# A change to a kernel

A Trainium2 kernel in raw Bass for eight cores. Each change is traced through the code before it is run; then its result is given, and at the end why.

## The inputs

From the reference program:

~~~python
kernel_name = 'mk_seq_postln_d2_jaxref_r8_f47f8d'
~~~

The reference program's inputs, by name, type and shape, before any split over the cores:

~~~text
L0_attn_x: float32 [4, 512, 256]
L0_attn_q_a_w: float32 [256, 192]
L0_attn_q_a_ln_w: float32 [192]
L0_attn_q_b_w: float32 [192, 3072]
L0_attn_kv_a_w: float32 [256, 128]
L0_attn_kv_a_ln_w: float32 [64]
L0_attn_kv_b_w: float32 [64, 4096]
L0_attn_o_w: float32 [2048, 256]
L0_ffn_gate_w: int32 [1024, 256]
L0_ffn_gate_scale: float32 [1024]
L0_ffn_up_w: int32 [1024, 256]
L0_ffn_up_scale: float32 [1024]
L0_ffn_down_w: int32 [256, 1024]
L0_ffn_down_scale: float32 [256]
L1_attn_w_qkv: float32 [256, 768]
L1_attn_w_out: float32 [256, 256]
L1_ffn_up_kernel: float32 [256, 1024]
L1_ffn_up_bias: float32 [1024]
L1_ffn_down_kernel: float32 [1024, 256]
L1_ffn_down_bias: float32 [256]
~~~

## The kernel

This version passes the check below. Parts that the changes do not touch are left out, as marked.

~~~python
from contextlib import ExitStack
import numpy as np
import concourse.bass as bass
from concourse import mybir
F32 = mybir.dt.float32
BF16 = mybir.dt.bfloat16
F32R = mybir.dt.float32r
U32 = mybir.dt.uint32
ALU = mybir.AluOpType
ACT = mybir.ActivationFunctionType
AX = mybir.AxisListType
P = 128
NCORES = 8
B, T, D = 4, 512, 256
SHARE = NCORES // B
TT = T // P
KD = D // P
H = 16
NP = H // 2
LN_EPS, RMS_EPS = 1e-5, 1e-6
NOPE, ROPE, VH, LAT, QL = 128, 64, 128, 64, 192
QH = NOPE + ROPE
QA = QL + LAT + ROPE
QREST = QL - P
SCALE0 = QH ** -0.5
STEPS = ((0, 1), (2,), (3,))
QOFF = (0, P, 0, 0)
PT_ROW = (TT - 1) * P
# ... lines 29 to 34 stand in the diff
KI = I // P
ZERO = 128.0
HD = D // H
OWN = P // SHARE
TO = T // SHARE
TOT = TO // P
HALF = T // 2
ROWS = 32
HG = P // ROWS
NG = H // HG
KEYS = tuple(2 * P * (t + 1) for t in range(TOT))
SPAN = tuple(TO - OWN * j for j in range(TT))
ST_AT = ((0, 0), (0, SPAN[0]), (1, 0), (1, SPAN[2]))
# ... lines 48 to 50 left out
PT_AT = (0, SPAN[0], SPAN[0] + SPAN[1], SPAN[0] + SPAN[1] + SPAN[2])
BS = 32
AMAX_PARTS = 4
BACK_PARTS = 4
NB = 2048 // BS
ROUND = 1.5 * 2.0 ** 22
FP4_MAX = 6.0
BUFS = 4
LAG0, LAG1 = 3, 4
NEG = -3.0e38
# ... lines 61 to 67 stand in the diff
C_ALL = C_HALF + 1
V_GATE, V_UP, V_BIAS, V_LNQ, V_ALL = 0, KI, 2 * KI, 3 * KI, 3 * KI + 2
R_DOWN, R_BIAS, R_LNKV, R_ALL = 0, D, 2 * D, 2 * D + LAT
class Chain:
    def __init__(self, engine, sem):
        self.engine, self.sem, self.n = engine, sem, 0
    def did(self, instruction):
        instruction.then_inc(self.sem, 1)
        self.n += 1
# ... lines 77 to 86 left out
class Prep:
    def __init__(self, sem):
        self.consts_loaded = sem("consts_loaded")
        self.bf_ready = sem("bf_ready")
# ... lines 91 to 99 left out
        self.wk_loaded = sem("wk_loaded")
        self.wv_loaded = sem("wv_loaded")
        self.wq_loaded = [sem(f"wq{g}_loaded") for g in range(GROUPS)]
        self.ow_loaded = [sem(f"ow{g}_loaded") for g in range(GROUPS)]
# ... lines 104 to 109 stand in the diff
        self.l1w_loaded = sem("l1w_loaded")
        self.lnq_scaled = sem("lnq_scaled")
        self.folded = sem("folded")
        self.fold_hi = sem("fold_hi")
        self.fold_lo = sem("fold_lo")
        self.rope_hi = sem("rope_hi")
        self.rope_lo = sem("rope_lo")
        self.wvo_out = sem("wvo_out")
        self.wvo_ready = sem("wvo_ready")
# ... lines 119 to 122 left out
        self.fp4_clipped = sem("fp4_clipped")
        self.fp4_rounded = sem("fp4_rounded")
        self.fp4_ready = sem("fp4_ready")
class Mla(Norm):
    def __init__(self, sem, stage):
# ... lines 128 to 135 left out
        self.lat_ready = sem(stage + "_lat_ready")
# ... lines 137 to 154 left out
        self.ctx_out = sem(stage + "_ctx_out")
# ... lines 156 to 199 left out
def build(nc, w, out):
    ctx = ExitStack()
    with ctx:
        def sb(name, shape, dt=F32):
            return ctx.enter_context(nc.sbuf_tensor(name, shape, dt))
        def sem(name):
            return ctx.enter_context(nc.semaphore(name))
        consts = sb("consts", [P, C_ALL])
        consts_bf = sb("consts_bf", [P, C_BF], BF16)
        zeros_bf = sb("zeros_bf", [P, 2 * P], BF16)
        params = sb("params", [P, V_ALL])
        prows = sb("prows", [P, R_ALL])
        eps = sb("eps", [P, 2])
        lnq_s = sb("lnq_s", [P, 2])
        x_tok = sb("x_tok", [P, TT, D])
        xT = sb("xT", [P, KD, T])
        res = sb("res", [P, TT, D])
        warm_bf = res[:, 0, :].bitcast(BF16)
        bn6 = sb("bn6", [P, TT, 6])
# ... lines 219 to 229 stand in the diff
        owncol_bf = consts_bf[:, C_OWNCOL:C_OWNCOL + OWN]
        sel = consts[:, C_SEL:C_SEL + OWN]
        selpad = consts[:, C_SELPAD:C_SELPAD + 2 * P].rearrange("p (a c) -> p a c", a=2)
        den_rows = consts[:, C_DEN:C_DEN + P]
        sign, half_scale = consts[:, C_SIGN:C_SIGN + 1], consts[:, C_HALF:C_HALF + 1]
        lnq = params[:, V_LNQ:V_LNQ + 2]
        down_scale = prows[:, R_DOWN:R_DOWN + D]
        down_bias = prows[:, R_BIAS:R_BIAS + D]
        lnkv = prows[:, R_LNKV:R_LNKV + LAT]
        eps_ln, eps_rms = eps[:, 0:1], eps[:, 1:2]
        arena = sb("arena", [P, 25988])
        arena_r = sb("arena_r", [P, 14336], F32R)
        def view(memory, at, dims):
            v = memory[:, at:at + int(np.prod(dims))]
            names = "abcd"[:len(dims)]
            if len(dims) == 1:
                return v
            return v.rearrange(f"p ({' '.join(names)}) -> p {' '.join(names)}", **dict(zip(names, dims)))
        class At:
            def __init__(self, memory, at=0):
                self.memory, self.at = memory, at
            def take(self, dims):
                v = view(self.memory, self.at, dims)
# ... lines 253 to 258 stand in the diff
        codes_at = r.at
        codes = [r.take([KD * I]) for _ in range(3)]
        wg, wu = (codes[m].rearrange("p (k i) -> p k i", k=KD) for m in range(2))
        wd = codes[2].rearrange("p (i d) -> p i d", i=KI)
        pT_at = At(arena)
        pT = [pT_at.take([(TT + 1) * PT_ROW]) for _ in range(2)]
        a.at = pT_at.at
        ctxT = a.take([NP, T])
        wvo = a.take([NP, D])
        fp4_at = a.at
        probs = [a.take([sum(PROBS)]) for _ in range(2)]
        ctab, stab = a.take([TT, ROPE]), a.take([TT, ROPE])
        crow, srow = a.take([T]), a.take([T])
        qkv = a.take([TT, QA])
        kaug = a.take([TT, 3 * LAT])
        kT = a.take([2, T])
        sq, qT = view(arena, a.at, [TT, QL + LAT]), a.take([2, T])
        krot, rot = view(arena, a.at, [2, TT, ROPE]), a.take([2, T])
        wqa = a.take([KD, QA])
        wkvT = a.take([2, H, LAT])
# ... lines 279 to 286 stand in the diff
        w4_up, w4_down = view(arena_r, 0, [KD, I]), view(arena_r, KD * I, [KI, D])
        q_at = r.at
        gate = f.take([BUFS, HALF])
        h_whole = f.take([BUFS, HALF])
        o = At(arena, fp4_at)
        offsets = [o.take([NB, BS]) for _ in range(2)]
        r = At(arena_r, codes_at)
        xoT = f.take([KD, TO])
        x_own = f.take([TOT, D])
        qA = r.take([NG, TO])
        kA, kB = r.take([NG, T]), r.take([NG, T])
        vaug = f.take([TT, H, ROWS])
        pT1 = [o.take([sum(SPAN)]) for _ in range(PT_BUFS)]
        nmax1 = f.take([2, TOT])
        diag = r.take([2, TO + OWN])
        ones = r.take([P])
        q_apart = view(arena_r, q_at, [H, TO])
        queries = view(arena_r, q_at, [H * TO + OWN])
        assert q_at + H * TO <= codes_at
        r = At(arena_r, q_at)
        x_parts1 = [r.take([KD, TO]) for _ in range(2)]
        h_parts1 = r.take([BUFS, 2, TO])
        ctx1 = f.take([NG, TO])
        ctx1n = f.take([NG, TO])
        inverse, inverse_rows = f.take([2, TOT * HG]), f.take([2, TOT * HG, ROWS])
        newton4 = f.take([4, TT])
        assert f.at <= fp4_at
        def w4_natural(m):
            return (w4_up, w4_down)[m].rearrange("p a b -> p (a b)")
        def probs_of(hh, q):
# ... lines 317 to 323 stand in the diff
        st_bank = ((bank[2], bank[3]), (bank[4], bank[5]))
        k_bank, q_bank, v_bank = ((bank[6], bank[4]), (bank[0], bank[7])), (bank[6], bank[4]), (bank[5], bank[6])
        def ctx1_of(i):
            return bank[6 + i % 2][:, 0:TO]
        def sums1_of(i):
            return bank[6 + i % 2][:, TO:TO + TOT * HG]
# ... lines 330 to 334 left out
        m1, f1, m2, f2 = Mla(sem, "mla"), Ffn(sem, "ffn0"), Mha(sem, "mha"), Ffn(sem, "ffn1")
        stored = sem("stored")
        block = ctx.enter_context(nc.Block())
        @block.sync
# ... lines 339 to 366 stand in the diff
            sp.wait_ge(stored, 16 * TOT)
        @block.gpsimd
        def _(pool):
            pool.memset(eps[:, 0:1], LN_EPS).then_inc(g.cleared, 1)
# ... lines 371 to 380 stand in the diff
                    pool.wait_ge(g.ints_loaded[m], 16)
                of = slice(part * KD * I // CAST_PARTS, (part + 1) * KD * I // CAST_PARTS)
                pool.tensor_scalar(codes[m][:, of], codes[m][:, of].bitcast(F32), -ZERO, None, ALU.add).then_inc(g.ints_cast, 1)
            for n in range(NP):
                for hh in range(2):
                    for q in range(TT):
                        pool.wait_ge(m1.inverted, 3 * (2 * n + hh) + (1, 1, 2, 3)[q])
# ... lines 388 to 393 stand in the diff
            root = Chain(pool, g.root_chain)
            def newton(z, half, tiles, nth):
                of = slice(half * tiles // 2, (half + 1) * tiles // 2)
# ... lines 397 to 399 left out
                root.did(pool.tensor_scalar(y, y, ROOT_GUESS, None, ALU.mult))
                for step in range(ROOT_STEPS):
                    root.wait()
                    root.did(pool.tensor_tensor(t, y, y, ALU.mult))
                    root.wait()
                    root.did(pool.tensor_tensor(t, t, minus, ALU.mult))
                    root.wait()
                    root.did(pool.tensor_scalar(t, t, 1.5, None, ALU.add))
                    root.wait()
                    if step < ROOT_STEPS - 1:
                        root.did(pool.tensor_tensor(y, t, y, ALU.mult))
# ... lines 411 to 417 stand in the diff
                    pool.wait_ge(g.fp4_step[m], step)
                else:
                    pool.wait_ge(g.fp4_offsets, m + 1)
                pool.tensor_tensor(blocks, blocks, by, op).then_inc(g.fp4_step[m], 1)
            for step in range(3):
                fp4_round(0, step)
            newton(m1, 1, TT, 1)
            fp4_round(1, 0)
            fp4_round(1, 1)
            pool.wait_ge(m1.res_done, 2)
            pool.memset(vaug.rearrange("p a b c -> p (a b c)"), 0.0).then_inc(g.cleared, 1)
            pool.wait_ge(g.cleared, 4)
            pool.memset(vaug[:, :, :, HD:HD + 1], 1.0).then_inc(g.cleared, 1)
            newton(f1, 0, TT, 2)
# ... lines 432 to 438 stand in the diff
            pool.wait_ge(f1.scaled, 2)
            pool.tensor_scalar(ones, zeros_bf[:, 0:P], 1.0, None, ALU.add).then_inc(g.cleared, 1)
            pool.tensor_copy(diag[:, :, TO:TO + OWN], zeros_bf[:, 0:2 * OWN].rearrange("p (a b) -> p a b", a=2)).then_inc(g.cleared, 1)
            fp4_scale(1)
            for m in range(2):
                pool.wait_ge(g.fp4_rounded, BACK_PARTS * (m + 1))
                pool.tensor_copy(w4_natural(m), offsets[m].rearrange("p n k -> p (n k)")).then_inc(g.fp4_ready, 1)
        @block.tensor
        def _(pe):
            def transposed(z, source, half, ready):
                for t in (2 * half, 2 * half + 1):
                    pe.wait_ge(ready, t + 1)
                    for k in range(KD):
                        at = k * HALF + t % 2 * P
                        last = pe.transpose(bank[half][:, at:at + P], source[:, t, k * P:(k + 1) * P], ident)
                last.then_inc(z.xs_T, 1)
            def keep_busy(products):
                for _ in range(products):
                    pe.matmul(bank[2][:, 0:4 * P], ident_bf, consts_bf[:, 0:4 * P], start=True, stop=True)
            z = m1
            pe.wait_ge(g.warm, 1)
            for _ in range(WARM):
                pe.matmul(bank[7][:, :], warm_bf[:, 0:P], warm_bf, start=True, stop=True)
            pe.wait_ge(g.xT_loaded, 16)
            pe.wait_ge(g.qa_loaded, 16)
            for t in range(TT):
                for k in range(KD):
                    last = pe.matmul(qa_bank[t][:, 0:QA], xT[:, k, t * P:(t + 1) * P], wqa[:, k, :],
                                     start=(k == 0), stop=(k == KD - 1))
                last.then_inc(z.qa_out, 1)
            def latents_T(order):
                for c in order:
                    for t in range(TT):
# ... lines 472 to 483 stand in the diff
                                        (slice(QREST, P), 1, slice(P, QL))):
                        at = (k * GH + h) * LAT
# ... lines 486 to 491 stand in the diff
                pe.matmul(to[:, :], w_lo[:, n, r, :], qn_hi[:, 0, :], start=False, stop=False)
                pe.matmul(to[:, :], w_hi[:, n, 1, r, :], qn_hi[:, 1, :], start=False, stop=False)
                return pe.matmul(to[:, :], w_hi[0:QREST, n, 1, r, :], qn_lo[0:QREST, 1, :], start=False, stop=True)
            def fold_rope(n):
                pe.wait_ge(g.fold_hi, 2 * (n // 2 + 1))
                pe.wait_ge(g.fold_lo, 2 * (n // 2 + 1))
                pe.wait_ge(g.rope_lo, 2 if n < ROPE_FIRST else 4)
# ... lines 499 to 501 left out
            def scores(n, hh, i, first):
                if not first:
# ... lines 504 to 507 left out
                for q in STEPS[i]:
                    to, wide, o = scores_bank[i], (q + 1) * P, QOFF[q]
                    pe.matmul(to[:, o:o + wide], qT[:, hh, q * P:(q + 1) * P], kT[:, hh, 0:wide], start=True, stop=False)
                    last = pe.matmul(to[:, o + q * P:o + wide], ident_bf, causal_bf, start=False, stop=True)
                last.then_inc(z.scored, 1)
            def transpose_probs(n, hh, i):
# ... lines 514 to 517 left out
                to = pT_bank[(3 * hh + i) % 2]
                for q in STEPS[i]:
                    for j in range(q + 1):
                        o = QOFF[q] + j * P
                        last = pe.transpose(to[:, o:o + P], probs_of(hh, q)[:, j * P:(j + 1) * P], ident)
                last.then_inc(z.probs_T, 1)
            def contexts(n):
                for i in range(3):
# ... lines 526 to 531 stand in the diff
                                         pT[hh][:, j * (PT_ROW + P):j * PT_ROW + T], start=(j == 0), stop=(j == TT - 1))
# ... lines 533 to 542 stand in the diff
                                     owT[:, GH * i + h, :], start=True, stop=True)
                last.then_inc(g.wvo_out, 1)
            def project(half, t, pairs):
                for c in pairs:
                    first, end = c == t % 2 == 0, c == NP - 1 and t % 2 == 1
                    last = pe.matmul(out_banks[half][:, (t % 2) * D:(t % 2 + 1) * D], ctxT[:, c, t * P:(t + 1) * P], wvo[:, c, :],
                                     start=first, stop=end)
                return last
            def head(n, hh, first=False, fold=False):
                last = (n, 0) if hh else (n - 1, 1)
# ... lines 553 to 562 stand in the diff
                        pe.wait_ge(z.nope_B, n + 1)
                        fold_nope(n + 1)
                    if i == 2 and n == NP - 1 and not hh:
# ... lines 566 to 573 stand in the diff
            pe.wait_ge(z.lat_d, 2)
# ... lines 575 to 585 stand in the diff
                head(n, 1)
            transpose_probs(NP - 1, 1, 0)
            pe.wait_ge(z.ctx_out, NP - 1)
            project(0, 0, range(EARLY, NP - 1))
            for i in (1, 2):
                transpose_probs(NP - 1, 1, i)
            project(0, 1, range(NP - 1))
            contexts(NP - 1)
            pe.wait_ge(z.exped, 8 * NP)
            project(1, 2, range(2))
            pe.wait_ge(z.ctx_out, NP)
            for t in (0, 1):
                last = project(0, t, (NP - 1,))
            last.then_inc(z.proj_out, 1)
            project(1, 2, range(2, NP))
            project(1, 3, range(EARLY))
            transposed(f1, x_tok, 0, z.ln_done)
            project(1, 3, range(EARLY, NP)).then_inc(z.proj_out, 1)
            def ffn(z, halves, inputs, hidden, ups, downs, lag):
                steps = halves * KI
                for u in range(steps + lag):
# ... lines 607 to 609 left out
                    if u < steps:
# ... lines 611 to 615 left out
                        for m, weights in enumerate(ups):
                            to = bank[2 + u % BUFS][:, m * HALF:(m + 1) * HALF]
# ... lines 618 to 629 left out
                    for t in range(2):
                        for part in range(2):
                            to, first, end = (bank[6 + half], 0, 1) if halves == 2 else (bank[6 + t], t, t)
                            last = pe.matmul(to[:, t * D:(t + 1) * D],
                                             hidden[:, (u - lag) % BUFS, part, t * P:(t + 1) * P], downs[:, i, :],
                                             start=(i == part == 0 and t == first), stop=(i == KI - 1 and part == 1 and t == end))
                        if halves == 1 and i == KI - 1 and t == 0:
                            last.then_inc(z.h_used, 1)
                    last.then_inc(z.h_used, 1)
            pe.wait_ge(g.ints_cast, 3 * CAST_PARTS)
# ... lines 640 to 645 stand in the diff
                    for k in range(KD):
                        last = pe.matmul(to, wk1[:, k, i * P:(i + 1) * P], xT[:, k, half * HALF:(half + 1) * HALF],
                                         start=(k == 0), stop=(k == KD - 1))
                    if i % 2:
                        last.then_inc(z.k_out, 1)
            def values_out(half):
                for t in (2 * half, 2 * half + 1):
                    for k in range(KD):
                        last = pe.matmul(v_bank[half][:, (t % 2) * D:(t % 2 + 1) * D], xT[:, k, t * P:(t + 1) * P],
                                         wv1[:, k, :], start=(k == 0), stop=(k == KD - 1))
# ... lines 656 to 672 left out
            for i in range(NG):
                if i % 2 == 0:
                    pe.wait_ge(z.k_ready, i // 2 + 1)
                to = q_bank[i // 2][:, (i % 2) * TO:(i % 2 + 1) * TO]
# ... lines 677 to 685 left out
            def rows(h):
                if h:
                    pe.wait_ge(z.maxed, TOT * h)
                for t in range(TOT):
                    to = rows_of(t)
# ... lines 691 to 693 left out
            def columns(h):
                if h >= 2:
                    pe.wait_ge(z.exped, 2 * (h - 1))
                for first, (wide, narrow) in enumerate(((0, TT - 1), (1, TT - 2))):
                    for keys in (kA, kB):
                        for j in (wide, narrow):
                            bank_j, at = ST_AT[j]
# ... lines 701 to 703 left out
                for part in range(2):
                    to = st_bank[h % 2][part]
# ... lines 706 to 767 left out
            pe.wait_ge(z.maxed, TOT * H)
# ... lines 769 to 783 left out
        def _(act):
# ... lines 785 to 803 left out
            for c, width in enumerate((QL, LAT)):
# ... lines 805 to 808 left out
            def cut_fold(i):
                act.wait_ge(g.folded, i + 1)
                for k in range(2):
                    act.activation(w_hi[:, 2 * i:2 * i + 2, k, 0, :],
                                   qfold_bank[i][:, k * GH * LAT:(k + 1) * GH * LAT].rearrange("p (a b) -> p a b", a=2),
                                   ACT.Copy, scale=lnq_s[:, k:k + 1]).then_inc(g.fold_hi, 1)
            def cut_rope(of, k):
                act.activation(w_hi[:, of, k, 1, :], wr[:, k, of], ACT.Copy, scale=lnq_s[:, k:k + 1]).then_inc(g.rope_hi, 1)
            def latents_kept(order):
                for c in order:
# ... lines 819 to 831 stand in the diff
                if n:
                    act.wait_ge(z.scored, 6 * n - 3 + 3 * hh)
                rows = slice(0, LAT) if hh == 0 else slice(LAT, P)
# ... lines 835 to 837 left out
            def values_folded(i):
                act.wait_ge(g.wvo_out, i + 1)
                copy(wvo[:, 2 * i:2 * i + 2, :].rearrange("p a b -> p (a b)"), vo_bank[i][:, :]).then_inc(g.wvo_ready, 1)
# ... lines 841 to 852 left out
                copy(pT[hh][:, 0:2 * P], banked[:, 0:2 * P])
                copy(pT[hh][:, PT_ROW + P:PT_ROW + 2 * P], banked[:, 2 * P:3 * P]).then_inc(z.pT_copied[0], 1)
# ... lines 855 to 873 stand in the diff
                            contexts_kept(n - 1)
                    if n < NP - 1 and hh:
                        nope(n + 1, 1)
            copy_probs(NP - 1, 1)
            contexts_kept(NP - 1)
            act.wait_ge(z.n_out, NP)
            for part in range(CLEAR_PARTS):
                of = slice(part * H // CLEAR_PARTS, (part + 1) * H // CLEAR_PARTS)
                copy(q_apart[:, of, :], zeros_bf[:].unsqueeze(1).broadcast_to([P, H // CLEAR_PARTS, TO])).then_inc(g.apart_cleared, 1)
            inverse_deviation(m1, 0, TT, 1)
# ... lines 884 to 908 left out
            def keys_kept(half):
                for i in range(NG // 2):
# ... lines 911 to 913 left out
            def values_kept(half):
                act.wait_ge(z.v_out, half + 1)
                act.wait_ge(g.cleared, 5)
                copy(vaug[:, 2 * half:2 * half + 2, :, 0:HD],
                     v_bank[half][:, :].rearrange("p (t h d) -> p t h d", t=2, h=H)).then_inc(z.v_ready, 1)
            inputs_kept(0)
            inverse_deviation(f1, 1, TT, 1)
# ... lines 921 to 926 stand in the diff
                               scale=sign).then_inc(z.q_first, 1)
            def queries_apart(engine_copy, r):
                of = slice(ROWS * r, ROWS * r + ROWS)
# ... lines 930 to 943 left out
            def exps1(h, part):
# ... lines 945 to 947 left out
                at = PT_AT[2 * part]
                act.activation(pT1[h % PT_BUFS][:, at:at + ST_WIDE[part]], st_of(h, part), ACT.Exp).then_inc(z.exped, 1)
# ... lines 950 to 959 left out
            act.wait_ge(z.pv_done, NG)
            copy(ctx1[:, NG - 1, :], ctx1_of(NG - 1)).then_inc(z.ctx_kept, 1)
# ... lines 962 to 964 left out
            for t in range(TOT):
                act.wait_ge(z.xs_T, t + 1)
                copy(x_parts1[0][:, :, t * P:(t + 1) * P], bank[t][:, 0:D].rearrange("p (k c) -> p k c", k=KD)).then_inc(z.xT_hi, 1)
# ... lines 968 to 981 left out
        def _(dve):
# ... lines 983 to 1012 left out
            dve.wait_ge(g.tables_loaded, 48)
# ... lines 1014 to 1030 left out
            dve.tensor_tensor(qkv[:, :, 0:QL], qkv[:, :, 0:QL], rms[:, 0, :].unsqueeze(2).broadcast_to([P, TT, QL]), ALU.mult)\
               .then_inc(z.lat_ready, 1)
            dve.wait_ge(g.lnq_scaled, 1)
            low = slice(QREST, P)
            def fold_low(i):
                dve.wait_ge(g.fold_hi, 2 * i + 2)
                of = slice(2 * i, 2 * i + 2)
                first, second = (qfold_bank[i][:, k * GH * LAT:(k + 1) * GH * LAT].rearrange("p (a b) -> p a b", a=2)
                                 for k in range(2))
                dve.scalar_tensor_tensor(w_lo[:, of, 0, :], first, lnq_s[:, 0:1], w_hi[:, of, 0, 0, :].bitcast(F32),
                                         ALU.mult, ALU.subtract).then_inc(g.fold_lo, 1)
                dve.scalar_tensor_tensor(w_hi[low, of, 1, 0, :], second[low], lnq_s[low, 1:2],
                                         w_hi[low, of, 1, 0, :].bitcast(F32), ALU.mult, ALU.subtract).then_inc(g.fold_lo, 1)
# ... lines 1044 to 1060 left out
            def copy_probs(n, hh, i):
                dve.wait_ge(z.probs_T, 6 * n + 3 * hh + i + 1)
                q, = STEPS[i]
                at = q * P
                to = pT[hh][:, at:at + (q + 1) * PT_ROW].rearrange("p (j c) -> p j c", c=PT_ROW)[:, :, 0:P]
                copy(to, pT_bank[(3 * hh + i) % 2][:, 0:(q + 1) * P].rearrange("p (j c) -> p j c", c=P)).then_inc(z.pT_copied[i], 1)
# ... lines 1067 to 1088 left out
            chain4 = Chain(dve, g.fp4_chain)
            def fp4_largest(part):
                m, part = divmod(part, AMAX_PARTS)
                if part == 0:
                    dve.wait_ge(g.fp4_loaded[m], 16)
                of, cols = (slice(part * width // AMAX_PARTS, (part + 1) * width // AMAX_PARTS) for width in (NB, KD * I))
                chain4.did(dve.tensor_reduce(amax[:, m, of], fp4[m][:, cols].rearrange("p (n k) -> p n k", k=BS), AX.X, ALU.max,
                                             apply_absolute_value=True))
            def fp4_nudge(part):
                m, part = divmod(part, AMAX_PARTS)
                cols = slice(part * KD * I // AMAX_PARTS, (part + 1) * KD * I // AMAX_PARTS)
                bits = fp4[m][:, cols].bitcast(U32)
                chain4.wait()
                chain4.did(dve.tensor_scalar(bits, bits, 0xFFFF0000, 0x8000, ALU.bitwise_and, ALU.bitwise_or))
            def fp4_scales():
                chain4.wait()
                chain4.did(dve.tensor_scalar(amax, amax, 1e-30, None, ALU.max))
                chain4.wait()
                chain4.did(dve.tensor_scalar(steps4.bitcast(U32), amax.bitcast(U32), 0x7F800000, None, ALU.bitwise_and))
                chain4.wait()
                dve.tensor_scalar(floor4, steps4, 0.25 * ROUND, None, ALU.mult)
                dve.tensor_scalar(unit4.bitcast(U32), steps4.bitcast(U32), 0x7F800000, None, ALU.bitwise_xor)
# ... lines 1111 to 1117 stand in the diff
                dve.scalar_tensor_tensor(offsets[m], offsets[m], ROUND, floor4[:, m, :].unsqueeze(2).broadcast_to([P, NB, BS]),
# ... lines 1119 to 1125 stand in the diff
                dve.wait_ge(g.fp4_step[m], 4)
                dve.transpose(offsets[m].rearrange("p n k -> p (n k)")[:, cols], fp4[m][:, cols]).then_inc(g.fp4_rounded, 1)
            for c, rows in enumerate((P, QREST)):
                dve.wait_ge(z.lat_a, c + 1)
# ... lines 1130 to 1142 stand in the diff
                    last = (n, 0) if hh else (n - 1, 1)
                    for i in range(3):
                        if i == 0 and n + hh:
                            inverses(*last, 2)
                        maxima(n, hh, i)
                        if i:
# ... lines 1149 to 1154 stand in the diff
                                rope_sum(n + 1, 0)
                            if i == 2:
# ... lines 1157 to 1173 stand in the diff
            def low_inputs(z, half, inputs):
                of = slice(half * HALF, (half + 1) * HALF)
                dve.wait_ge(z.xT_hi, half + 1)
                dve.tensor_tensor(inputs[1][:, :, of], bank[half][:, :].rearrange("p (k t) -> p k t", k=KD),
# ... lines 1178 to 1185 left out
            for half in range(2):
                dve.wait_ge(z.proj_out, half + 1)
                of = slice(2 * half, 2 * half + 2)
# ... lines 1189 to 1193 left out
                else:
                    normalise(z, half, TT, x_tok)
# ... lines 1196 to 1201 stand in the diff
                                  down_scale.unsqueeze(1).broadcast_to([P, 2, D]), ALU.mult).then_inc(z.scaled, 1)
                dve.wait_ge(z.scaled, half + 1)
                dve.tensor_tensor(res[:, of, :], res[:, of, :], x_tok[:, of, :], ALU.add).then_inc(z.res_done, 1)
            for u in range(2 * KI + 1):
                if u < 2 * KI:
                    dve.wait_ge(z.gated, u + 1)
                    dve.scalar_tensor_tensor(h_whole[:, u % BUFS, :], bank[2 + u % BUFS][:, HALF:2 * HALF],
# ... lines 1209 to 1214 left out
                if u == BUFS:
                    normalise(m1, 1, TT, x_tok)
# ... lines 1217 to 1229 left out
            def low_keys(half):
                for i in range(NG // 2):
                    dve.wait_ge(z.k_first, 2 * half + i + 1)
                    of = (slice(None), slice(2 * i, 2 * i + 2), slice(half * HALF, (half + 1) * HALF))
                    dve.tensor_tensor(kB[of], k_bank[half][i][:, :].rearrange("p (a b) -> p a b", a=2), kA[of].bitcast(F32),
                                      ALU.subtract).then_inc(z.k_ready, 1)
            low_keys(0)
            dve.wait_ge(z.own_T, 1)
# ... lines 1238 to 1243 stand in the diff
                                         half_scale, qA[:, 2 * i:2 * i + 2, :].bitcast(F32), ALU.mult, ALU.add)\
                    .then_inc(z.q_ready, 1)
            dve.wait_ge(z.q_ready, 2)
            dve.wait_ge(g.apart_cleared, CLEAR_PARTS)
            for r in (0, 1):
                of = slice(ROWS * r, ROWS * r + ROWS)
# ... lines 1250 to 1281 left out
            for t in range(TOT):
                dve.wait_ge(z.proj_out, t + 1)
                dve.tensor_tensor(res[:, t, :], bank[t][:, 0:D], x_own[:, t, :], ALU.add).then_inc(z.res_done, 1)
# ... lines 1285 to 1293 left out
            dve.tensor_tensor(x_own, x_own, down_bias.unsqueeze(1).broadcast_to([P, TOT, D]), ALU.add).then_inc(z.scaled, 1)
            for u in range(KI):
                low_hidden(z, u, h_parts1)
            for t in range(TOT):
                dve.wait_ge(z.h_used, KI + t)
                dve.wait_ge(z.scaled, 1)
                dve.tensor_tensor(res[:, t, :], bank[6 + t][:, t * D:(t + 1) * D], x_own[:, t, :], ALU.add).then_inc(z.res_done, 1)
# ... lines 1301 to 1312 left out
def _constants(share):
# ... lines 1314 to 1324 left out
    first = (np.arange(P) % ROWS) < HD
# ... lines 1326 to 1333 left out
def kernel(L0_attn_x, L0_attn_q_a_w, L0_attn_q_a_ln_w, L0_attn_q_b_w, L0_attn_kv_a_w, L0_attn_kv_a_ln_w,
# ... lines 1335 to 1350 left out
    shared["gate_codes"] = _tiled(np.asarray(L0_ffn_gate_w).T).reshape(P, -1)
    shared["up_codes"] = _tiled(np.asarray(L0_ffn_up_w).T).reshape(P, -1)
    shared["down_codes"] = _tiled(np.asarray(L0_ffn_down_w).T).reshape(P, -1)
# ... lines 1354 to 1358 left out
    for name, at in (("wq1", 0), ("wk1", D)):
        heads = qkv[:, at:at + D].reshape(D, H, 1, HD)
        shared[name] = _tiled(np.concatenate([heads, heads], axis=2).reshape(D, H * ROWS))
    shared["wv1"] = _tiled(qkv[:, 2 * D:])
# ... lines 1363 to 1369 left out
    for core in range(NCORES):
        batch, share = divmod(core, SHARE)
        maps.append(dict(shared, x_tok=np.ascontiguousarray(_tiled(x[batch])), xT=np.ascontiguousarray(_tiled(x[batch].T)),
                         consts=_constants(share)))
# ... lines 1374 to 1386 left out
~~~

## The check

Each version is built for the chip and then run in the instruction-level simulator with its race detector on. The run must end, and the outputs must be finite and agree with the reference within bounds. A version can fail by a data race, a semaphore race, a deadlock, NaN or inf, wrong values, a read of memory that it has not written, or a refusal by the build. The simulator fills memory that was never written with NaN and refuses most reads of bytes that still belong to an earlier tile.

## Change 1, to the kernel above

~~~diff
--- before.py
+++ after.py
@@ -29,6 +29,9 @@
 PROBS = (P, 2 * P, 3 * P, 4 * P)
 EARLY = 3
 ROPE_FIRST = 2
+FOLD_FIRST = 2
+VALUES_FROM = 3
+FP4_FROM = 4
 GROUPS = 4
 GH = H // GROUPS
 I = 1024
@@ -61,7 +64,7 @@
 ROOT_GUESS, ROOT_STEPS = 1.835257e-20, 3
 CAST_PARTS = 8
 CLEAR_PARTS = 4
-CAST_FROM = 4
+CAST_FROM = 6
 WARM, BUSY = 10, (9, 2, 5)
 C_IDENT, C_CAUSAL, C_OWNROW, C_OWNCOL, C_BF = 0, P, 2 * P, 4 * P, 4 * P + OWN
 C_SEL, C_SELPAD, C_DEN, C_SIGN, C_HALF = C_BF, C_BF + OWN, C_BF + OWN + 2 * P, C_BF + OWN + 3 * P, C_BF + OWN + 3 * P + 1
@@ -104,6 +107,9 @@
         self.wr_loaded = sem("wr_loaded")
         self.tables_loaded = sem("tables_loaded")
         self.rows_loaded = sem("rows_loaded")
+        self.prows_loaded = sem("prows_loaded")
+        self.consts_rest = sem("consts_rest")
+        self.rope_rest_loaded = sem("rope_rest_loaded")
         self.x_loaded = sem("x_loaded")
         self.ints_loaded = [sem(f"ints{m}_loaded") for m in range(3)]
         self.fp4_loaded = [sem(f"fp4_{m}_loaded") for m in range(2)]
@@ -219,11 +225,7 @@
         mv = sb("mv", [P, TT, 2])
         lnv = sb("lnv", [P, TT])
         rstd = sb("rstd", [P, TT])
-        fp4 = [sb(f"fp4_{m}", [P, KD * I]) for m in range(2)]
-        wq1 = sb("wq1", [P, KD, NG * P])
-        wk1 = sb("wk1", [P, KD, NG * P])
-        wv1 = sb("wv1", [P, KD, D])
-        wo1 = sb("wo1", [P, NG, D])
+        late = sb("late", [P, 2 * KD * I + 2 * KD * NG * P + KD * D + NG * D])
         ident, ident_bf = consts[:, C_IDENT:C_IDENT + P], consts_bf[:, C_IDENT:C_IDENT + P]
         causal_bf = consts_bf[:, C_CAUSAL:C_CAUSAL + P]
         ownrow_bf = consts_bf[:, C_OWNROW:C_OWNROW + 2 * P]
@@ -253,6 +255,14 @@
                 self.at += int(np.prod(dims))
                 assert self.at <= self.memory.shape[1], (self.at, dims)
                 return v
+        n4 = KD * I
+        l = At(late)
+        fp4 = [l.take([n4]) for _ in range(2)]
+        wq1, wk1 = l.take([KD, NG * P]), l.take([KD, NG * P])
+        wv1, wo1 = l.take([KD, D]), l.take([NG, D])
+        l = At(late)
+        wqT, owT = l.take([H, QL]), l.take([H, D])
+        assert H * QL <= 2 * n4 <= H * QL + GH * D
         a, r = At(arena), At(arena_r)
         w_hi, w_lo = r.take([NP, 2, 2, P]), r.take([NP, 2, P])
         qn_hi, qn_lo = r.take([2, T]), r.take([2, T])
@@ -279,8 +289,6 @@
         wr = a.take([2, NP, P])
         nmax, psum, weight, ssq, lnr, rms = (a.take([2, TT]) for _ in range(6))
         amax, steps4, floor4, unit4, back4 = (a.take([2, NB]) for _ in range(5))
-        wqT = view(arena, 0, [H, QL])
-        owT = view(arena, pT_at.at, [H, D])
         f, r = At(arena), At(arena_r)
         x_parts = [r.take([KD, T]) for _ in range(2)]
         h_parts = r.take([BUFS, 2, HALF])
@@ -317,7 +325,7 @@
             return probs[hh][:, sum(PROBS[:q]):sum(PROBS[:q + 1])]
         bank = [ctx.enter_context(nc.psum_tensor(f"bank{i}", [P, 512], F32)) for i in range(8)]
         qa_bank, lat_bank = (bank[2], bank[5], bank[6], bank[0]), (bank[5], bank[6], bank[0], bank[2])
-        qfold_bank, vo_bank = (bank[3], bank[4], bank[1], bank[7]), (bank[3], bank[4], bank[7], bank[3])
+        qfold_bank, vo_bank = (bank[3], bank[4], bank[7], bank[7]), (bank[7],) * GROUPS
         scores_bank, pT_bank, fold_bank, n_bank, ctx_bank = bank[0:3], bank[3:5], bank[5], bank[6], bank[7]
         out_banks = (bank[6], bank[1])
         rows_bank = (bank[0], bank[1])
@@ -339,28 +347,36 @@
         def _(sp):
             sp.dma_start(xT[:], w["xT"]).then_inc(g.xT_loaded, 16)
             sp.dma_start(wqa, w["wqa"]).then_inc(g.qa_loaded, 16)
+            sp.dma_start(lnkv, w["prows"][:, R_LNKV:R_LNKV + LAT].broadcast_to([P, LAT])).then_inc(g.tables_loaded, 16)
+            sp.dma_start(ctab, w["cos_tok"]).then_inc(g.tables_loaded, 16)
+            sp.dma_start(stab, w["sin_tok"]).then_inc(g.tables_loaded, 16)
+            sp.dma_start(consts[:, 0:C_OWNROW], w["consts"][:, 0:C_OWNROW]).then_inc(g.consts_loaded, 16)
             sp.dma_start(wkvT[:, 0], w["wkvT"][:, 0]).then_inc(g.wk_loaded, 16)
-            for i in range(GROUPS):
-                sp.dma_start(wqT[:, GH * i:GH * i + GH, :], w["wqT"][:, GH * i:GH * i + GH, :]).then_inc(g.wq_loaded[i], 16)
-                if i == 1:
-                    sp.dma_start(prows[:], w["prows"].broadcast_to([P, R_ALL])).then_inc(g.tables_loaded, 16)
-                    sp.dma_start(ctab, w["cos_tok"]).then_inc(g.tables_loaded, 16)
-                    sp.dma_start(stab, w["sin_tok"]).then_inc(g.tables_loaded, 16)
-                if i == 2:
-                    sp.dma_start(consts[:], w["consts"]).then_inc(g.consts_loaded, 16)
-                    sp.dma_start(wr[:, :, 0:ROPE_FIRST, :], w["wr"][:, :, 0:ROPE_FIRST, :]).then_inc(g.wr_loaded, 16)
+            def queries_in(i):
+                of = slice(GH * i, GH * i + GH)
+                sp.dma_start(wqT[:, of, :], w["wqT"][:, of, :]).then_inc(g.wq_loaded[i], 16)
+            queries_in(0)
+            sp.dma_start(wr[:, :, 0:ROPE_FIRST, :], w["wr"][:, :, 0:ROPE_FIRST, :]).then_inc(g.wr_loaded, 16)
+            queries_in(1)
             sp.dma_start(crow, w["cos_rows"]).then_inc(g.rows_loaded, 16)
             sp.dma_start(srow, w["sin_rows"]).then_inc(g.rows_loaded, 16)
+            queries_in(2)
+            sp.dma_start(wr[:, :, ROPE_FIRST:NP, :], w["wr"][:, :, ROPE_FIRST:NP, :]).then_inc(g.rope_rest_loaded, 16)
+            queries_in(3)
             sp.dma_start(wkvT[:, 1], w["wkvT"][:, 1]).then_inc(g.wv_loaded, 16)
             for i in range(GROUPS):
-                sp.dma_start(owT[:, GH * i:GH * i + GH, :], w["owT"][:, GH * i:GH * i + GH, :]).then_inc(g.ow_loaded[i], 16)
-                if i == 1:
-                    sp.dma_start(wr[:, :, ROPE_FIRST:NP, :], w["wr"][:, :, ROPE_FIRST:NP, :]).then_inc(g.ow_loaded[i], 16)
+                of = slice(GH * i, GH * i + GH)
+                sp.dma_start(owT[:, of, :], w["owT"][:, of, :]).then_inc(g.ow_loaded[i], 16)
+            sp.dma_start(consts[:, C_OWNROW:C_ALL], w["consts"][:, C_OWNROW:C_ALL]).then_inc(g.consts_rest, 16)
+            sp.dma_start(prows[:, 0:R_LNKV], w["prows"][:, 0:R_LNKV].broadcast_to([P, R_LNKV])).then_inc(g.prows_loaded, 16)
             sp.dma_start(x_tok[:], w["x_tok"]).then_inc(g.x_loaded, 16)
-            for m, name in enumerate(("fp4_up", "fp4_down")):
-                sp.dma_start(fp4[m][:], w[name]).then_inc(g.fp4_loaded[m], 16)
+            sp.wait_ge(g.folded, GROUPS)
+            sp.dma_start(fp4[0], w["fp4_up"]).then_inc(g.fp4_loaded[0], 16)
+            sp.wait_ge(g.wvo_out, 1)
+            sp.dma_start(fp4[1], w["fp4_down"]).then_inc(g.fp4_loaded[1], 16)
+            sp.wait_ge(g.wvo_out, GROUPS)
             for to, name in ((wq1, "wq1"), (wk1, "wk1"), (wv1, "wv1"), (wo1, "wo1")):
-                sp.dma_start(to[:], w[name]).then_inc(g.l1w_loaded, 16)
+                sp.dma_start(to, w[name]).then_inc(g.l1w_loaded, 16)
             for t in range(TOT):
                 sp.wait_ge(f2.ln_done, t + 1)
                 sp.dma_start(out[:, t, :], x_tok[:, t, :]).then_inc(stored, 16)
@@ -371,10 +387,7 @@
             pool.memset(eps[:, 1:2], RMS_EPS).then_inc(g.cleared, 1)
             pool.memset(zeros_bf[:], 0.0).then_inc(g.cleared, 1)
             pool.wait_ge(g.consts_loaded, 16)
-            pool.tensor_copy(consts_bf[:], consts[:, 0:C_BF]).then_inc(g.bf_ready, 1)
-            pool.wait_ge(m1.lat_ready, 1)
-            for m, name in enumerate(("gate_codes", "up_codes", "down_codes")):
-                pool.dma_start(codes[m], w[name]).then_inc(g.ints_loaded[m], 16)
+            pool.tensor_copy(consts_bf[:, 0:C_OWNROW], consts[:, 0:C_OWNROW]).then_inc(g.bf_ready, 1)
             def codes_cast(part):
                 m, part = divmod(part, CAST_PARTS)
                 if part == 0:
@@ -388,6 +401,12 @@
                         probs_q = probs_of(hh, q)
                         pool.tensor_tensor(probs_q, probs_q, weight[:, hh, q:q + 1].broadcast_to([P, PROBS[q]]), ALU.mult)\
                             .then_inc(m1.weights, 1)
+                    if n == hh == 0:
+                        for m, name in enumerate(("gate_codes", "up_codes", "down_codes")):
+                            pool.dma_start(codes[m], w[name]).then_inc(g.ints_loaded[m], 16)
+                    if n == 1 and not hh:
+                        pool.wait_ge(g.consts_rest, 16)
+                        pool.tensor_copy(consts_bf[:, C_OWNROW:C_BF], consts[:, C_OWNROW:C_BF]).then_inc(g.bf_ready, 1)
                     for u in range(2 * (2 * n + hh) - CAST_FROM, 2 * (2 * n + hh) - CAST_FROM + 2):
                         if 0 <= u < 3 * CAST_PARTS:
                             codes_cast(u)
@@ -411,7 +430,7 @@
                     else:
                         pool.tensor_tensor(rstd[:, of], t, y, ALU.mult).then_inc(z.rstd_ready, 1)
             def fp4_round(m, step):
-                blocks = fp4[m][:].rearrange("p (n k) -> p n k", k=BS)
+                blocks = fp4[m].rearrange("p (n k) -> p n k", k=BS)
                 op, by = ((ALU.add, offsets[m]), (ALU.subtract, offsets[m]),
                           (ALU.mult, unit4[:, m, :].unsqueeze(2).broadcast_to([P, NB, BS])))[step]
                 if step:
@@ -432,7 +451,7 @@
             fp4_round(1, 2)
             def fp4_scale(m):
                 pool.wait_ge(g.fp4_clipped, m + 1)
-                blocks = fp4[m][:].rearrange("p (n k) -> p n k", k=BS)
+                blocks = fp4[m].rearrange("p (n k) -> p n k", k=BS)
                 pool.tensor_tensor(blocks, blocks, back4[:, m, :].unsqueeze(2).broadcast_to([P, NB, BS]), ALU.mult)\
                     .then_inc(g.fp4_step[m], 1)
             fp4_scale(0)
@@ -472,12 +491,7 @@
                         src = (qkv[:, t, 0:P], qkv[:, t, P:2 * P], kaug[:, t, 0:P], kaug[:, t, LAT:3 * LAT])[c]
                         last = pe.transpose(lat_bank[c][:, t * P:(t + 1) * P], src, ident)
                     last.then_inc(z.lat_T, 1)
-            pe.wait_ge(g.wk_loaded, 16)
-            for i in range(GROUPS):
-                if i == GROUPS - 1:
-                    pe.wait_ge(g.consts_loaded, 16)
-                    pe.wait_ge(z.lat_ready, 1)
-                    latents_T((0, 1))
+            def fold_weights(i):
                 pe.wait_ge(g.wq_loaded[i], 16)
                 for h in range(GH):
                     for rows, k, of in ((slice(0, P), 0, slice(0, P)), (slice(0, QREST), 1, slice(P, QL)),
@@ -486,6 +500,12 @@
                         last = pe.matmul(qfold_bank[i][rows, at:at + LAT], wqT[:, GH * i + h, of],
                                          wkvT[:, 0, GH * i + h, :], start=True, stop=True)
                 last.then_inc(g.folded, 1)
+            pe.wait_ge(g.wk_loaded, 16)
+            fold_weights(0)
+            pe.wait_ge(g.consts_loaded, 16)
+            pe.wait_ge(z.lat_ready, 1)
+            latents_T((0, 1))
+            fold_weights(1)
             def fold_queries(to, n, r):
                 pe.matmul(to[:, :], w_hi[:, n, 0, r, :], qn_hi[:, 0, :], start=True, stop=False)
                 pe.matmul(to[:, :], w_hi[:, n, 0, r, :], qn_lo[:, 0, :], start=False, stop=False)
@@ -526,6 +546,10 @@
                     pe.wait_ge(z.pT_copied[i], 2 * n + 2)
                 if n:
                     pe.wait_ge(z.ctx_out, n)
+                if n < GROUPS - FOLD_FIRST:
+                    pe.wait_ge(g.fold_lo, 2 * (FOLD_FIRST + n + 1))
+                elif n < GROUPS + VALUES_FROM - 1:
+                    pe.wait_ge(g.wvo_ready, n - VALUES_FROM + 2)
                 for j in range(TT):
                     for hh in range(2):
                         last = pe.matmul(ctx_bank[LAT * hh:LAT * hh + LAT, j * P:T], kaug[:, j, 2 * LAT:3 * LAT],
@@ -533,10 +557,7 @@
                 last.then_inc(z.pv_done, 1)
             def fold_values(i):
                 pe.wait_ge(g.wv_loaded, 16)
-                pe.wait_ge(g.ow_loaded[i], 32 if i == 1 else 16)
-                pe.wait_ge(g.fold_lo, 2 * (1, 2, 4, 1)[i])
-                if i == 3:
-                    pe.wait_ge(g.wvo_ready, 1)
+                pe.wait_ge(g.ow_loaded[i], 16)
                 for h in range(GH):
                     r = LAT * (h % 2)
                     last = pe.matmul(vo_bank[i][r:r + LAT, (h // 2) * D:(h // 2 + 1) * D], wkvT[:, 1, GH * i + h, :],
@@ -553,10 +574,18 @@
                 scores(n, hh, 0, first)
                 if hh and n:
                     contexts(n - 1)
+                if (n, hh) == (0, 1):
+                    fold_weights(FOLD_FIRST)
+                if (n, hh) == (2, 0):
+                    pe.wait_ge(z.ctx_out, 1)
+                    fold_weights(FOLD_FIRST + 1)
+                if not hh and VALUES_FROM <= n < VALUES_FROM + GROUPS:
+                    pe.wait_ge(z.ctx_out, n - 1)
+                    fold_values(n - VALUES_FROM)
+                if (n, hh) == (0, 1):
+                    pe.wait_ge(g.fold_lo, 2 * FOLD_FIRST)
                 for i in range(3):
-                    if first:
-                        fold_values(i + 1)
-                    else:
+                    if not first:
                         transpose_probs(*last, i)
                     if i == 2 and fold:
                         fold_rope(n + 1)
@@ -566,8 +595,6 @@
                         pe.wait_ge(z.nope_B, NP)
                         pe.wait_ge(z.ctx_out, EARLY)
                         project(0, 0, range(EARLY))
-                    if first and i == 0:
-                        pe.wait_ge(g.fold_lo, 6)
                     if i < 2:
                         scores(n, hh, i + 1, first)
             pe.wait_ge(z.lat_a, 2)
@@ -575,11 +602,9 @@
             fold_rope(0)
             latents_T((2, 3))
             fold_nope(0)
-            fold_values(0)
             pe.wait_ge(g.bf_ready, 1)
             pe.wait_ge(z.lat_a, 4)
             head(0, 0, first=True, fold=True)
-            pe.wait_ge(g.wvo_ready, GROUPS)
             head(0, 1)
             for n in range(1, NP):
                 head(n, 0, fold=n < NP - 1)
@@ -640,6 +665,8 @@
             ffn(f1, 2, x_parts, h_parts, (wg, wu), wd, LAG0)
             z = m2
             pe.wait_ge(g.l1w_loaded, 64)
+            pe.wait_ge(g.consts_rest, 16)
+            pe.wait_ge(g.bf_ready, 2)
             def keys_out(half):
                 for i in range(NG):
                     to = k_bank[half][i // 2][:, (i % 2) * HALF:(i % 2 + 1) * HALF]
@@ -819,13 +846,11 @@
                     act.wait_ge(z.lat_T, c + 1)
                     copy((qn_hi[:, 0, :], qn_hi[:, 1, :], kT[:, 0, :], kT[:, 1, :])[c], lat_bank[c][:, :]).then_inc(z.lat_a, 1)
             cut_fold(0)
-            cut_fold(1)
             act.wait_ge(g.wr_loaded, 16)
             for k in range(2):
                 cut_rope(slice(0, ROPE_FIRST), k)
-            cut_fold(2)
             latents_kept((0, 1))
-            cut_fold(3)
+            cut_fold(1)
             latents_kept((2, 3))
             def nope(n, hh):
                 act.wait_ge(z.n_out, n + 1)
@@ -855,19 +880,19 @@
             def contexts_kept(n):
                 act.wait_ge(z.pv_done, n + 1)
                 copy(ctxT[:, n, :], ctx_bank[:, :]).then_inc(z.ctx_out, 1)
-            values_folded(0)
-            act.wait_ge(g.ow_loaded[1], 32)
-            cut_rope(slice(ROPE_FIRST, NP), 0)
             for n in range(NP):
                 for hh in range(2):
                     for i in range(3):
                         if i == 0 and n + hh:
                             copy_probs(*((n, 0) if hh else (n - 1, 1)))
                         exps(n, hh, i)
-                        if n + hh == 0:
-                            values_folded(i + 1)
-                            if i == 0:
-                                cut_rope(slice(ROPE_FIRST, NP), 1)
+                        if n + hh == 0 and i < 2:
+                            act.wait_ge(g.rope_rest_loaded, 16)
+                            cut_rope(slice(ROPE_FIRST, NP), i)
+                        if i == 0 and (n, hh) in ((0, 1), (2, 0)):
+                            cut_fold(FOLD_FIRST + n // 2)
+                        if i == 0 and not hh and VALUES_FROM <= n < VALUES_FROM + GROUPS:
+                            values_folded(n - VALUES_FROM)
                         if n < NP - 1 and hh and i == 0:
                             nope(n + 1, 0)
                         if n and hh and i == 1:
@@ -921,6 +946,7 @@
             keys_kept(0)
             values_kept(0)
             inputs_kept(1)
+            act.wait_ge(g.consts_rest, 16)
             for i in range(NG // 2):
                 act.wait_ge(z.q_out, i + 1)
                 act.activation(qA[:, 2 * i:2 * i + 2, :], q_bank[i][:, :].rearrange("p (a b) -> p a b", a=2), ACT.Copy,
@@ -1111,7 +1137,7 @@
                 chain4.did(dve.tensor_scalar(back4, steps4, 0.5, None, ALU.mult))
             def fp4_powers(m):
                 chain4.wait()
-                chain4.did(dve.tensor_scalar(offsets[m].rearrange("p n k -> p (n k)").bitcast(U32), fp4[m][:].bitcast(U32),
+                chain4.did(dve.tensor_scalar(offsets[m].rearrange("p n k -> p (n k)").bitcast(U32), fp4[m].bitcast(U32),
                                              0x7F800000, None, ALU.bitwise_and))
             def fp4_offset(m):
                 chain4.wait()
@@ -1119,7 +1145,7 @@
                                          ALU.mult, ALU.max).then_inc(g.fp4_offsets, 1)
             def fp4_clip(m):
                 dve.wait_ge(g.fp4_step[m], 3)
-                dve.tensor_scalar(fp4[m][:], fp4[m][:], FP4_MAX / 2, -FP4_MAX / 2, ALU.min, ALU.max).then_inc(g.fp4_clipped, 1)
+                dve.tensor_scalar(fp4[m], fp4[m], FP4_MAX / 2, -FP4_MAX / 2, ALU.min, ALU.max).then_inc(g.fp4_clipped, 1)
             def fp4_back(part):
                 m, part = divmod(part, BACK_PARTS)
                 cols = slice(part * KD * I // BACK_PARTS, (part + 1) * KD * I // BACK_PARTS)
@@ -1130,13 +1156,11 @@
                 dve.tensor_tensor(qn_lo[0:rows, c, :], lat_bank[c][0:rows, :], qn_hi[0:rows, c, :].bitcast(F32),
                                   ALU.subtract).then_inc(z.lat_d, 1)
             fold_low(1)
-            fold_low(2)
             dve.wait_ge(g.rows_loaded, 32)
             rope_start(0)
             rope_swapped(0)
             rope_sum(0, 0)
             rope_sum(0, 1)
-            fold_low(3)
             for n in range(NP):
                 fold = n < NP - 1
                 for hh in range(2):
@@ -1149,6 +1173,8 @@
                             inverses(n, hh, i - 1)
                         if i and n + hh == 0:
                             (cut_rope_first, cut_rope_second)[i - 1](slice(ROPE_FIRST, NP), i + 2)
+                        if i == 1 and (n, hh) in ((0, 1), (2, 0)):
+                            fold_low(FOLD_FIRST + n // 2)
                         if fold and hh:
                             if i == 0:
                                 rope_swapped(n + 1)
@@ -1157,17 +1183,16 @@
                                 rope_sum(n + 1, 1)
                         if i and n + hh:
                             copy_probs(*last, i)
-                        u = 2 * (n - 1) + hh
+                        u = 2 * (n - FP4_FROM) + hh
                         if i == 0 and 0 <= u < 2 * AMAX_PARTS:
                             fp4_largest(u)
                             fp4_nudge(u)
-                        if i == 0 and u == 2 * AMAX_PARTS:
-                            fp4_scales()
                     if fold and not hh:
                         rope_start(n + 1)
             inverses(NP - 1, 1, 2)
             for i in (1, 2):
                 copy_probs(NP - 1, 1, i)
+            fp4_scales()
             for m in range(2):
                 fp4_powers(m)
                 fp4_offset(m)
@@ -1196,6 +1221,7 @@
                     low_inputs(f1, 0, x_parts)
             z = f1
             def sums(half):
+                dve.wait_ge(g.prows_loaded, 16)
                 dve.wait_ge(z.h_used, (half + 1) * KI)
                 of = slice(2 * half, 2 * half + 2)
                 dve.tensor_tensor(res[:, of, :], bank[6 + half][:, :].rearrange("p (t d) -> p t d", t=2),
@@ -1238,6 +1264,7 @@
             copy(xoT.rearrange("p a b -> p (a b)"), bank[2][:, :]).then_inc(z.ownT_d, 1)
             dve.wait_ge(z.own_out, 1)
             copy(x_own.rearrange("p a b -> p (a b)"), bank[3][:, :]).then_inc(z.own_kept, 1)
+            dve.wait_ge(g.consts_rest, 16)
             for i in range(NG // 2):
                 dve.wait_ge(z.q_first, i + 1)
                 dve.scalar_tensor_tensor(qA[:, 2 * i:2 * i + 2, :], q_bank[i][:, :].rearrange("p (a b) -> p a b", a=2),
~~~

### Trace

**Step 1, inventory.**
- Constants: `FOLD_FIRST` 2, `VALUES_FROM` 3, `FP4_FROM` 4, `CAST_FROM` 4 to 6. New semaphores: `prows_loaded`, `consts_rest`, `rope_rest_loaded`.
- SBUF: `fp4`, `wq1`, `wk1`, `wv1`, `wo1` become views of `late`. `wqT` and `owT` move there from `arena`.
- PSUM: `qfold_bank` becomes banks 3, 4, 7, 7. `vo_bank` becomes bank 7 four times, shared with `ctx_bank`.
- SP: DMAs are reordered and `consts`, `prows` split. `fp4` and layer-1 weight loads wait on `folded` and `wvo_out`.
- Pool: `consts_bf` is filled in two copies. Code DMAs move behind the first weights.
- PE: `fold_weights` and `fold_values` spread over heads; waits in `contexts` and `head` change.
- ACT, DVE: `cut_fold`, `values_folded`, `cut_rope`, `fold_low`, `fp4_*` move. New waits cover `consts_rest` and `prows_loaded`.

**Step 2, layout of `late`.** Its size is 4096 + 2048 + 512 + 1024 = 7680 floats, the sum of the removed tensors, so SBUF does not grow. `fp4[0]` is 0..2048, `fp4[1]` 2048..4096, `wq1` 4096..5120, `wk1` to 6144, `wv1` to 6656, `wo1` to 7680. `wqT` is 16·192 = 3072 floats, at 0..3072. `owT` is 3072..7168, with group 0 at 3072..4096. The assertion reads 3072 <= 4096 <= 4096 and holds.

**Step 3, are the aliased bytes free when reloaded?** `fp4[0]` touches only `wqT`, and SP waits `g.folded, GROUPS`, which all four folds must raise. `fp4[1]` touches the tail of `wqT` and `owT` group 0; `sp.wait_ge(g.wvo_out, 1)` follows the last product reading that group. The layer-1 weights touch `owT` groups 1 to 3, and the wait is `wvo_out, GROUPS`. Each increment sits on the last matmul; the Trainium skill's TensorE page states that matmuls complete in program order. The reads are finished at each wait.

**Step 4, could SP stall something it must still feed?** Before its first new wait SP has issued `consts_rest`, `prows`, `x_tok`, all `wq`, `ow`, `wv` and `wr` pieces. Behind the waits lie only `fp4`, `l1w` and stores. DVE wants `fp4_loaded[0]` at n = 4 (u = 0), while fold 3 is at head (2,0). It wants `fp4_loaded[1]` at u = 4, n = 6, while `wvo_out` 1 comes at head (3,0). PE wants `l1w_loaded` 64 after `f1`; the last `fold_values` is at head (6,0). No cycle arises.

**Step 5, banks 3 and 4 early on.** `fold_weights(0)` writes bank 3 and `fold_weights(1)` bank 4. The next printed writes are `transpose_probs(0,0,·)` in head (0,1), through `pT_bank`. PE first waits `fold_lo, 2 * FOLD_FIRST` = 4, so both `fold_low` calls, each behind its ACT reads through `fold_hi`, are done. The removed `fold_lo, 6` wait guarded bank 1 as a fold bank; bank 1 holds no fold now, so that removal leaves nothing exposed.

**Step 6, bank 7, first trips.** In head (0,1) PE writes fold 2. ACT reads it in `cut_fold(2)` after `exps(0,1,0)`. DVE's `fold_low(2)` waits `fold_hi` 6, which separates the two readers. `contexts(0)`, in head (1,1), waits `fold_lo` 2·(2+0+1) = 6. ACT keeps it at (1,1), i = 1, giving `ctx_out` 1. Head (2,0) waits `ctx_out` 1 before fold 3. `contexts(1)`, in head (2,1), waits `fold_lo` 8. Every change of user has a wait.

**Step 7, bank 7, middle and last trips.** Head (3,0) waits `ctx_out` 2, then `fold_values(0)`; `contexts(2)` waits `wvo_ready` 2 − 3 + 2 = 1. Head (4,0) waits `ctx_out` 3, and `contexts(3)` waits `wvo_ready` 2. Head (6,0) waits `ctx_out` 5, and `contexts(5)` in head (6,1) waits 4. For n = 6 there is no fold before it, and the condition `n < 6` correctly stops. Accumulation bits: `contexts` starts each half at j = 0 over all T columns, and the fold products are all `start=True, stop=True`, so leftover data cannot be added in.

**Step 8, can those waits lock?** ACT at (0,1) first runs `copy_probs(0,0)`, needing a transpose that PE issues after fold 2 and after `fold_lo` 4. The latter comes from `fold_low(1)`, before DVE's head loop. ACT's `cut_fold(2)` then needs only `folded` 3, already raised. DVE at i = 1 waits `fold_hi` 6; PE first waits `fold_lo` 6 in head (1,1). At (3,0) PE waits on `contexts_kept(1)` from (2,1), whose scores precede it. Progress continues.

**Step 9, operands of the folds.** `fold_rope(4)`, in head (3,0), needs `fold_hi` and `fold_lo` 6, folded in (0,1). `fold_rope(6)`, in (5,0), needs 8, folded in (2,0). For the late rope weights ACT waits `rope_rest_loaded` and raises `rope_hi` to 3 and 4 at i = 0, 1; DVE calls with 3 and 4 at i = 1, 2. `fold_rope(2)` needs `rope_lo` 4 only in head (1,0). The deleted `wvo_ready, GROUPS` wait is replaced for `project` in head (7,0) by the one in `contexts(5)`.

**Step 10, split constants.** `ident`, `ident_bf` and `causal_bf` lie in columns 0..2P, covered by `consts_loaded` and `bf_ready` 1. The rest is guarded by `consts_rest` on Pool, PE, ACT and DVE, and PE waits `bf_ready` 2 in `m2`. Does `keep_busy` read `consts_bf[:, 0:4 * P]` too early? Its calls are not printed; none appears in the printed stage-one code. Any call after `m2` begins is behind `bf_ready` 2. Pool's second copy writes other columns than PE reads meanwhile.

**Step 11, split rows.** `lnkv`, `ctab`, `stab` give 48, matching `tables_loaded, 48`. `down_scale` is read in `sums` behind `prows_loaded`; the printed `down_bias` read comes later on the same engine. Other readers, if any, are in omitted lines.

**Step 12, Pool and fp4 counts.** Casts: u = 2(2n+hh) − 6 reaches 22, 23 at 2n+hh = 14, so all 24 parts run, matching `3 * CAST_PARTS`. Code DMAs precede the first cast at 2n+hh = 3, and `codes` shares no printed bytes with a live stage-one tensor. The fp4 parts u = 0..7 fill n = 4..7, and `fp4_scales` follows them, before `fp4_powers`. Pool's `consts_rest` wait is fed by a DMA issued before SP blocks.

**Step 13, legality.** The new views are F32 APs, and slicing, `rearrange` and `bitcast` are used on such views already. ACT and DVE read PSUM; Pool does not.

**Step 14, weighing.** No printed line leaves a hazard open. The riskiest new access is bank 7, shared by folds, values and contexts, closed by the `fold_lo`, `wvo_ready` and `ctx_out` waits in `contexts` and `head`. The residual doubt is unseen readers of `prows`, `consts` or `consts_bf`. The forecast is that the version should pass.

Verdict before the run: it passes the check (chance of passing: 84 in 100).

### Result

The version passed the check. It also gave the right result on a Trainium2 chip.

## Why change 1 passed

A near version failed with a semaphore race:

~~~text
SemaphoreRace: SP (I-72) increments semaphore 100:consts_loaded from 16 to 32 and is not ordered after Pool (I-95)'s wait for it >= 16, which can be met by SP (I-57) (incremented it to 16) and also by this update: on hardware the wait may pass after either.
~~~

From that version to this one:

~~~diff
--- before.py
+++ after.py
@@ -109,4 +109,5 @@
         self.rows_loaded = sem("rows_loaded")
         self.prows_loaded = sem("prows_loaded")
+        self.consts_rest = sem("consts_rest")
         self.rope_rest_loaded = sem("rope_rest_loaded")
         self.x_loaded = sem("x_loaded")
@@ -367,5 +368,5 @@
                 of = slice(GH * i, GH * i + GH)
                 sp.dma_start(owT[:, of, :], w["owT"][:, of, :]).then_inc(g.ow_loaded[i], 16)
-            sp.dma_start(consts[:, C_OWNROW:C_ALL], w["consts"][:, C_OWNROW:C_ALL]).then_inc(g.consts_loaded, 16)
+            sp.dma_start(consts[:, C_OWNROW:C_ALL], w["consts"][:, C_OWNROW:C_ALL]).then_inc(g.consts_rest, 16)
             sp.dma_start(prows[:, 0:R_LNKV], w["prows"][:, 0:R_LNKV].broadcast_to([P, R_LNKV])).then_inc(g.prows_loaded, 16)
             sp.dma_start(x_tok[:], w["x_tok"]).then_inc(g.x_loaded, 16)
@@ -405,5 +406,5 @@
                             pool.dma_start(codes[m], w[name]).then_inc(g.ints_loaded[m], 16)
                     if n == 1 and not hh:
-                        pool.wait_ge(g.consts_loaded, 32)
+                        pool.wait_ge(g.consts_rest, 16)
                         pool.tensor_copy(consts_bf[:, C_OWNROW:C_BF], consts[:, C_OWNROW:C_BF]).then_inc(g.bf_ready, 1)
                     for u in range(2 * (2 * n + hh) - CAST_FROM, 2 * (2 * n + hh) - CAST_FROM + 2):
@@ -665,5 +666,5 @@
             z = m2
             pe.wait_ge(g.l1w_loaded, 64)
-            pe.wait_ge(g.consts_loaded, 32)
+            pe.wait_ge(g.consts_rest, 16)
             pe.wait_ge(g.bf_ready, 2)
             def keys_out(half):
@@ -946,5 +947,5 @@
             values_kept(0)
             inputs_kept(1)
-            act.wait_ge(g.consts_loaded, 32)
+            act.wait_ge(g.consts_rest, 16)
             for i in range(NG // 2):
                 act.wait_ge(z.q_out, i + 1)
@@ -1264,5 +1265,5 @@
             dve.wait_ge(z.own_out, 1)
             copy(x_own.rearrange("p a b -> p (a b)"), bank[3][:, :]).then_inc(z.own_kept, 1)
-            dve.wait_ge(g.consts_loaded, 32)
+            dve.wait_ge(g.consts_rest, 16)
             for i in range(NG // 2):
                 dve.wait_ge(z.q_first, i + 1)
~~~

One place that is easy to break is the split of `consts` into two DMAs on SP. Columns `0:C_OWNROW` are needed early, so Pool waits `consts_loaded, 16` and then copies them into `consts_bf`; the remaining columns are fetched later.

The version holds because the late DMA ends in `.then_inc(g.consts_rest, 16)`. `consts_loaded` therefore receives one increment of 16, and that wait can be met only by the early DMA. On Pool, ACT and DVE the printed reads of the late columns follow a wait for `consts_rest, 16`; PE waits for that and for `bf_ready, 2` at the start of `m2`. The calls of `keep_busy` are not printed.

The near version counted both DMAs on `consts_loaded` and let the late readers wait for 32. The message names that pair: SP I-72 raises the semaphore from 16 to 32, and Pool I-95's wait for 16 can be met by I-57 "and also by this update". The late waits for 32 are a full total; the fault is the early wait for a partial one, while SP issues the second DMA without any order after that wait or after the first DMA's increment.

The rule is the message's. The Trainium skill's page "DMA: Bandwidth & Descriptors" agrees: DMAs in flight on one semaphore can fill each other's count, and completion is not FIFO per issuing engine. On a chip the early copy could then read columns that have not all landed; that harm was not run.

The trace in hindsight. The forecast was right. Step 10 covers the place where the near version failed, since it assigns the early columns to `consts_loaded` and "The rest" to `consts_rest`. It checks who waits for which bytes, but does not ask whether a second DMA could meet the early wait for 16, which is the question the near version failed on. Its remark on `keep_busy`, and the doubt in steps 11 and 14 about other readers of `prows`, `consts` and `consts_bf`, rested on left-out lines. The passing check found no race or unwritten read among those readers, and the chip run gave the right result.

To carry over. When one load is split into several DMAs and some reader waits for only the first part, check that the later part counts on its own semaphore or is issued only after that wait or after the first part's increment; where nothing orders it so, a shared semaphore is sound only for waits on the full total.
